# A change to a kernel

A Trainium2 kernel in Tile for eight cores. Each change is traced through the code before it is run; then its result is given, and at the end why.

## The inputs

From the reference program:

~~~python
kernel_name = 'mk_prb_d2_jaxref_r8_de883c'
~~~

The reference program's inputs, by name, type and shape, before any split over the cores:

~~~text
L0_attn_x: bfloat16 [32, 256, 128]
L0_attn_Wq: bfloat16 [128, 128]
L0_attn_bq: bfloat16 [128]
L0_attn_Wk: bfloat16 [128, 128]
L0_attn_bk: bfloat16 [128]
L0_attn_Wv: bfloat16 [128, 128]
L0_attn_bv: bfloat16 [128]
L0_attn_Wo: bfloat16 [128, 128]
L0_attn_bo: bfloat16 [128]
L0_ffn_gate_w: bfloat16 [8, 128]
L0_ffn_gate_b: bfloat16 [8]
L0_ffn_w1: bfloat16 [8, 512, 128]
L0_ffn_b1: bfloat16 [8, 512]
L0_ffn_w2: bfloat16 [8, 128, 512]
L0_ffn_b2: bfloat16 [8, 128]
L1_attn_W_qkv: bfloat16 [128, 384]
L1_attn_b_qkv: bfloat16 [384]
L1_attn_ln_w: bfloat16 [128]
L1_attn_ln_b: bfloat16 [128]
L1_ffn_shared_w1: bfloat16 [512, 128]
L1_ffn_shared_w2: bfloat16 [128, 512]
L1_ffn_experts_w1: bfloat16 [8, 512, 128]
L1_ffn_experts_w2: bfloat16 [8, 128, 512]
L1_ffn_gate_w: bfloat16 [8, 128]
~~~

## The kernel

This version passes the check below. Parts that the changes do not touch are left out, as marked.

~~~python
import contextlib
import numpy as np
import concourse.bass as bass
from concourse import mybir
BF = mybir.dt.bfloat16
HF = mybir.dt.float16
F32 = mybir.dt.float32
ALU = mybir.AluOpType
ACT = mybir.ActivationFunctionType
AX = mybir.AxisListType
RG = [list(range(8))]
ALL = ("core_a", "core_b", "hbm")
CAP = 64
def input_shard_spec():
    return {
        "L0_attn_x": (None, ALL, None),
        "L0_ffn_w1": (ALL, None, None),
        "L0_ffn_w2": (ALL, None, None),
        "L1_ffn_experts_w1": (ALL, None, None),
        "L1_ffn_experts_w2": (ALL, None, None),
    }
def _consts():
# ... lines 23 to 27 left out
    upper = p[:, None] < p[None]
    iota = np.broadcast_to(np.arange(1, CAP + 1)[None], (128, CAP))
    heads = (p[:, None] // 8 == np.arange(16)[None])
    ch = np.concatenate([ident, upper, iota, heads], axis=1).astype(np.float16)
    k, q = p[:, None], p[None]
    same = (k // 32 == q // 32)
# ... lines 34 to 37 left out
def kernel(tc, ins, outs):
    nc = tc.nc
    V, S, G, T, D = nc.vector, nc.scalar, nc.gpsimd, nc.tensor, nc.sync
    full = lambda t: t[tuple(slice(None) for _ in t.shape)]
    ins = {k: full(v) for k, v in ins.items()}
# ... lines 43 to 49 left out
    with st:
        sb = st.enter_context(tc.sbuf_pool(name="sb", bufs=1))
        wk = st.enter_context(tc.sbuf_pool(name="wk", bufs=2))
        ps = st.enter_context(tc.psum_pool(name="ps", bufs=2))
        dr = st.enter_context(tc.tile_pool(name="dr", bufs=1, space=bass.MemoryType.DRAM))
        def pst(shape, dt=F32, tag="mm"):
            return ps.tile(shape, dt, name="pt", tag=tag, bufs={"mm": 3, "sc": 2, "d": 1}[tag])
        epst = sb.tile([128, 1], F32, name="epst")
        V.memset(epst[:], 1e-5)
        warm = sb.tile([128, 1], F32, name="warm")
        S.activation(out=warm[:], in_=epst[:], func=ACT.Sqrt, bias=epst[:])
        x_sb = sb.tile([128, 8, 128], BF, name="x_sb")
# ... lines 62 to 64 left out
        ch = sb.tile([128, 272 + CAP], HF, name="ch")
        D.dma_start(out=ch[:], in_=ch_d[:, :])
        cf = sb.tile([128, 13], F32, name="cf")
        S.dma_start(out=cf[:], in_=cf_d[:, :])
        wnat = sb.tile([128, 4, 128], BF, name="wnat", tag="wnat")
        for i, n in ((1, "Wk"), (2, "Wv"), (0, "Wq"), (3, "Wo")):
            D.dma_start(out=wnat[:, i, :], in_=ins["L0_attn_" + n])
        bqk = sb.tile([128, 4], BF, name="bqk")
        D.dma_start(out=bqk[:, 1:2], in_=ins["L0_attn_bk"].unsqueeze(1))
        D.dma_start(out=bqk[:, 0:1], in_=ins["L0_attn_bq"].unsqueeze(1))
        rows = sb.tile([128, 5, 128], BF, name="rows")
        def bcast(q, dst, src):
            q.dma_start(out=dst, in_=src.unsqueeze(0).broadcast_to([128, src.shape[0]]))
        bcast(D, rows[:, 0, :], ins["L0_attn_bv"])
        wl = sb.tile([128, 24, 128], BF, name="wl", tag="wl")
        S.dma_start(out=wl[:, 0:4, :], in_=ins["L0_ffn_w1"].rearrange("e (n p) d -> p (e n) d", p=128))
        S.dma_start(out=wl[:, 4:8, :], in_=ins["L0_ffn_w2"].rearrange("e d (n p) -> d (e n) p", p=128))
        gnat = sb.tile([16, 128], BF, name="gnat")
        D.dma_start(out=gnat[0:8, :], in_=ins["L0_ffn_gate_w"])
        D.dma_start(out=gnat[8:16, :], in_=ins["L1_ffn_gate_w"])
        gb = sb.tile([128, 8], BF, name="gb")
        bcast(D, gb[:], ins["L0_ffn_gate_b"])
        b1n = sb.tile([32, 128], BF, name="b1n")
        D.dma_start(out=b1n[:], in_=ins["L0_ffn_b1"].rearrange("e (n p) -> (e n) p", p=128))
        b2p = sb.tile([128, 1024], BF, name="b2p")
        bcast(D, b2p[:], ins["L0_ffn_b2"].flatten())
        bcast(D, rows[:, 1, :], ins["L0_attn_bo"])
        bcast(D, rows[:, 2, :], ins["L1_attn_b_qkv"][256:384])
        bcast(D, rows[:, 3, :], ins["L1_attn_ln_w"])
        bcast(D, rows[:, 4, :], ins["L1_attn_ln_b"])
        D.dma_start(out=wl[:, 8:12, :], in_=ins["L1_ffn_experts_w1"].rearrange("e (n p) d -> p (e n) d", p=128))
        D.dma_start(out=wl[:, 12:16, :], in_=ins["L1_ffn_experts_w2"].rearrange("e d (n p) -> d (e n) p", p=128))
        D.dma_start(out=wl[:, 16:20, :], in_=ins["L1_ffn_shared_w1"].rearrange("(n p) d -> p n d", p=128))
        D.dma_start(out=wl[:, 20:24, :], in_=ins["L1_ffn_shared_w2"].rearrange("d (n p) -> d n p", p=128))
        pid = D.partition_id()
        wqkv = sb.tile([128, 384], BF, name="wqkv")
        D.dma_start(out=wqkv[:], in_=ins["L1_attn_W_qkv"])
        D.dma_start(out=bqk[:, 2:4], in_=ins["L1_attn_b_qkv"][0:256].rearrange("(n p) -> p n", p=128), allow_slow_non_contiguous=True)
        masks = sb.tile([128, 2, 128], F32, name="masks")
        D.dma_start(out=masks[:, 0, :], in_=own_d[:, :])
        D.dma_start(out=masks[:, 1, :], in_=halo_d[bass.ds(pid, 1), :, :].flatten_outer_dims())
        idh = ch[:, 0:128]
        upp = ch[:, 128:256]
        iot = ch[:, 256:256 + CAP]
        m8 = cf[:, 0:8]
        m4 = cf[:, 8:12]
        sl1 = cf[:, 12:13]
        idb = sb.tile([128, 128], BF, name="idb")
        V.tensor_copy(out=idb[:], in_=idh)
        hdb = sb.tile([128, 16], BF, name="hdb")
        V.tensor_copy(out=hdb[:], in_=ch[:, 256 + CAP:272 + CAP])
        oneh = sb.tile([128, 128], HF, name="oneh")
        G.memset(oneh[:], 1.0)
        class Norm:
            def __init__(self, src):
                self.src = src
                self.xn = sb.tile([128, 8, 128], HF, name="xn", tag="xn")
                self.xT = sb.tile([128, 1024], HF, name="xT", tag="xT")
                self.mv, self.rs, self.pt = {}, {}, {}
            def stats(self, h):
                stt = wk.tile([128, 4, 6], F32, name="stt", tag="stt")
                mv = self.mv[h] = wk.tile([128, 4, 2], F32, name="mv", tag="mv")
                for i in range(4):
                    V.bn_stats(out=stt[:, i, :], in_=self.src[:, 4 * h + i, :])
                for i in range(4):
                    V.bn_aggr(out=mv[:, i, :], in_=stt[:, i, :])
            def rstd(self, h):
                rs = self.rs[h] = wk.tile([128, 4], F32, name="rs", tag="rs")
                S.activation(out=rs[:], in_=self.mv[h][:, :, 1], func=ACT.Sqrt, bias=epst[:])
                V.reciprocal(out=rs[:], in_=rs[:])
            def apply(self, h, pool=()):
                pt = self.pt[h] = pst([128, 4, 128], HF)
                for i in range(4):
                    j = 4 * h + i
                    (G if i in pool else V).tensor_scalar(out=self.xn[:, j, :], in0=self.src[:, j, :], scalar1=self.mv[h][:, i, 0:1], scalar2=self.rs[h][:, i:i + 1], op0=ALU.subtract, op1=ALU.mult)
                for i in range(4):
                    T.transpose(out=pt[:, i, :], in_=self.xn[:, 4 * h + i, :], identity=idh)
            def evac(self, h, eng):
                dst = self.xT[:].rearrange("d (p j) -> d p j", j=8)[:, :, 4 * h:4 * h + 4]
                src = self.pt[h][:].rearrange("d j p -> d p j")
                if eng is S:
                    S.copy(out=dst, in_=src)
                else:
                    V.tensor_copy(out=dst, in_=src)
        wT = sb.tile([128, 4, 128], BF, name="wT")
        for i in (1, 2, 0, 3):
            pt = pst([128, 128], BF)
            T.transpose(out=pt[:], in_=wnat[:, i, :], identity=idb[:])
            S.copy(out=wT[:, i, :], in_=pt[:])
        wo4 = sb.tile([128, 4, 128], BF, name="wo4")
        for i in range(4):
            G.tensor_scalar(out=wo4[:, i, :], in0=wT[:, 3, :], scalar1=m4[:, i:i + 1], scalar2=None, op0=ALU.mult)
        bf32 = sb.tile([128, 4], F32, name="bf32")
        V.tensor_copy(out=bf32[:, 0:2], in_=bqk[:, 0:2])
        n0 = Norm(x_sb)
        n0.stats(0)
        n0.rstd(0)
        n0.stats(1)
        n0.rstd(1)
        n0.apply(0)
        n0.evac(0, S)
        n0.apply(1)
        n0.evac(1, V)
        xn0, xT0 = n0.xn, n0.xT
        K3 = sb.tile([128, 8192], HF, name="K3")
        kall = K3[:].rearrange("p (r f) -> p r f", r=8)
        w0all = sb.tile([128, 8, 1024], BF, name="w0all", tag="w0")
        vall_d = dr.tile([8, 128, 1024], HF, name="vall_d")
        w1_d = dr.tile([8, 128, 1024], BF, name="w1_d")
        xtd = dr.tile([8, 128, 1024], HF, name="xtd")
        od = [K3[:, 4096 * c:4096 * c + 4096].bitcast(BF).rearrange("p (r f) -> p r f", r=8) for c in range(2)]
        kmx = sb.tile([16, 8, 1], F32, name="kmx")
        cc = st.enter_context(tc.collective(replica_groups=RG, shared_outs=[K3[:], kmx[:], w0all[:], vall_d[:], w1_d[:], xtd[:]], sems=9))
        sems = list(cc.sems)
        def gather(out_ap, in_ap, pat):
            sem = sems.pop(0)
            inc = cc.remote_dma_broadcast_einops(out_ap, in_ap, remote_sem=sem, repeat=pat)
            cc.wait_inc(sem, inc, acquire=[out_ap])
        SB_, DR_ = "R p f -> S p R f", "R p f -> S R p f"
        ET = mybir.EngineType
        st.enter_context(tc.manual_schedule(engines={ET.PE, ET.Activation, ET.DVE, ET.Pool}))
        def gate_logits(xT, col):
            pt = pst([128, 64])
            xTs = xT[:].rearrange("d (p j) -> d j p", j=8)
            for j in range(8):
                T.matmul(out=pt[:, j * 8:(j + 1) * 8], lhsT=xTs[:, j, :], rhs=gT[:, col:col + 8], start=True, stop=True)
            return pt
        def rank(selh, gsz, name):
            pt = pst([128, 8, 8])
            T.matmul(out=pt[:].rearrange("p j e -> p (j e)"), lhsT=upp, rhs=selh[:].rearrange("p j e -> p (j e)"), start=True, stop=(gsz == 1))
            if gsz == 2:
                sv = selh[:].rearrange("p (a t) e -> p a t e", t=2)
                pv = pt[:].rearrange("p (a t) e -> p a t e", t=2)
                T.matmul(out=pv[:, :, 1, :], lhsT=oneh[:], rhs=sv[:, :, 0, :], start=False, stop=True)
            pe = sb.tile([128, 2, 8, 8], HF, name="pe_" + name, tag="pe")
            V.scalar_tensor_tensor(out=pe[:, 0, :, :], in0=pt[:], scalar=1.0, in1=selh[:], op0=ALU.add, op1=ALU.mult)
            return pe
        def rows_t(pe, ng, name):
            tp = pst([64, 2, 128], HF)
            ts = sb.tile([64, 2, 128], HF, name="ts_" + name, tag="ts")
            for k in range(ng):
                T.transpose(out=tp[:, k, :], in_=pe[:, k, :, :].rearrange("p j e -> p (j e)"), identity=idh)
            V.tensor_copy(out=ts[:, 0:ng, :], in_=tp[:, 0:ng, :])
            return ts
        def rows_bcast(ts, ng, gsz, dst, name):
            rd = dr.tile([ng, 8, 8, 128], HF, name="rd_" + name)
            for k in range(ng):
                D.dma_start(out=rd[k], in_=ts[:, k, :])
                for h in range(2):
                    src = rd[k].rearrange("(a h t) e c -> h a t e c", h=2, t=gsz)[h]
                    D.dma_start(out=dst[k][64 * h:64 * h + 64, :], in_=src.flatten().unsqueeze(0).broadcast_to([64, 4096]) if False else
                                src.rearrange("a t e c -> a (t e c)").unsqueeze(0).broadcast_to([64, 8 // (2 * gsz), gsz * 1024]))
        gT = sb.tile([128, 16], HF, name="gT")
        pt = pst([128, 16], BF)
        T.transpose(out=pt[:], in_=gnat[:], identity=idb[0:16, 0:16])
        V.tensor_copy(out=gT[:], in_=pt[:])
        b1T = sb.tile([128, 32], F32, name="b1T")
        pt = pst([128, 32], BF)
        T.transpose(out=pt[:], in_=b1n[:], identity=idb[0:32, 0:32])
        V.tensor_copy(out=b1T[:], in_=pt[:])
        kT = sb.tile([128, 1024], HF, name="kT", tag="kT")
        for h in range(2):
# ... lines 227 to 229 left out
            if h == 0:
                S.activation(out=kT[:, hs], in_=pt[:], func=ACT.Identity, bias=bf32[:, 1:2])
            else:
                V.tensor_scalar(out=kT[:, hs], in0=pt[:], scalar1=bf32[:, 1:2], scalar2=None, op0=ALU.add)
        gather(kall, kT[:], SB_)
        sq = sb.tile([128, 2, 1024], BF, name="sq", tag="E00")
        nrm = sb.tile([16, 2], F32, name="nrm")
        def norms_mm(k):
            pt = pst([16, 1024], tag="sc")
            for n in range(2):
                T.matmul(out=pt[:, n * 512:(n + 1) * 512], lhsT=hdb[:], rhs=sq[:, k, n * 512:(n + 1) * 512], start=True, stop=True)
            return pt
        def norms_max(k, pt):
            V.tensor_reduce(out=nrm[:, k:k + 1], in_=pt[:], axis=AX.X, op=ALU.max)
        S.activation(out=sq[:, 0, :], in_=kT[:], func=ACT.Square)
        qT = sb.tile([128, 1024], HF, name="qT", tag="qT")
        for h in range(2):
            hs = slice(h * 512, (h + 1) * 512)
            pt = pst([128, 512])
            T.matmul(out=pt[:], lhsT=wT[:, 0, :], rhs=xT0[:, hs], start=True, stop=True)
            S.activation(out=qT[:, hs], in_=pt[:], func=ACT.Identity, bias=bf32[:, 0:1])
        S.activation(out=sq[:, 1, :], in_=qT[:], func=ACT.Square)
        pt = gate_logits(xT0, 0)
        lg = sb.tile([128, 8, 8], F32, name="lg", tag="lg")
        V.tensor_tensor(out=lg[:], in0=pt[:].rearrange("p (i e) -> p i e", e=8), in1=gb[:].unsqueeze(1).broadcast_to([128, 8, 8]), op=ALU.add)
        mx = sb.tile([128, 8], F32, name="mx")
        V.tensor_reduce(out=mx[:], in_=lg[:], axis=AX.X, op=ALU.max)
        sel0 = sb.tile([128, 8, 8], HF, name="sel0", tag="sel")
        V.tensor_tensor(out=sel0[:], in0=lg[:], in1=mx[:].unsqueeze(2).broadcast_to([128, 8, 8]), op=ALU.is_equal)
        norms_max(0, norms_mm(0))
        gather(kmx[:], nrm[:, 0:1], SB_)
        pe0 = rank(sel0, 2, "l0")
        wtl = sb.tile([128, 24, 128], BF, name="wtl")
        def wt_transpose(h, eng):
            pt = pst([128, 512], BF)
            for i in range(4):
                T.transpose(out=pt[:, i * 128:(i + 1) * 128], in_=wl[:, 4 * h + i, :], identity=idb[:])
            dst = wtl[:, 4 * h:4 * h + 4, :].rearrange("p n d -> p (n d)")
            if eng is S:
                S.copy(out=dst, in_=pt[:])
            else:
                V.tensor_copy(out=dst, in_=pt[:])
        wt_transpose(0, S)
        wt_transpose(1, S)
        gather(w0all[:], wtl[:, 0:8, :].rearrange("p n d -> p (n d)"), SB_)
        qbd = sb.tile([128, 32, 2, 8, 16], HF, name="qbd", tag="qbd")
        qv = qT[:].rearrange("p (b s q j) -> p b s q j", s=4, q=2, j=4)
        def qbd_build(qh, j):
            V.tensor_scalar(out=qbd[:, :, qh, j, :].rearrange("p b (s j) -> p b s j", j=4), in0=qv[:, :, :, qh, :], scalar1=m8[:, j:j + 1], scalar2=None, op0=ALU.mult)
        for j in range(8):
            qbd_build(0, j)
        vt = sb.tile([128, 8, 128], HF, name="vt", tag="vt")
        for h in range(2):
            pt = pst([128, 512])
            for i in range(4):
                T.matmul(out=pt[:, i * 128:(i + 1) * 128], lhsT=xT0[:, (4 * h + i) * 128:(4 * h + i + 1) * 128], rhs=wT[:, 2, :], start=True, stop=True)
            V.tensor_tensor(out=vt[:, 4 * h:4 * h + 4, :], in0=pt[:].rearrange("p (i d) -> p i d", d=128), in1=rows[:, 0:1, :].broadcast_to([128, 4, 128]), op=ALU.add)
        gather(vall_d[:], vt[:].rearrange("p n d -> p (n d)"), DR_)
        norms_max(1, norms_mm(1))
# ... lines 289 to 292 left out
        kre = sb.tile([128, 32, 256], HF, name="kre", tag="kre")
        for c in range(4):
            V.tensor_copy(out=kre[:, 8 * c:8 * c + 8, :].rearrange("p b (r s) -> p b r s", s=32),
                          in_=kall.rearrange("p r (b s) -> p b r s", s=32)[:, 8 * c:8 * c + 8, :, :])
            if c == 0:
                V.tensor_reduce(out=nrm[:, 0:1], in_=kmx[:], axis=AX.XY, op=ALU.max)
                uns = sb.tile([16, 1], HF, name="uns")
                V.tensor_scalar(out=uns[:], in0=nrm[:, 0:1], scalar1=nrm[:, 1:2], scalar2=6400.0, op0=ALU.mult, op1=ALU.is_gt)
                pt = pst([128, 1])
                T.matmul(out=pt[:], lhsT=oneh[0:16, :], rhs=uns[:], start=True, stop=True)
                esc = sb.tile([128, 1], F32, name="esc")
                V.tensor_scalar(out=esc[:], in0=pt[:], scalar1=0.5, scalar2=None, op0=ALU.is_lt)
        vall = sb.tile([128, 2, 4, 1024], HF, name="vall", tag="vall")
        for R in range(8):
            D.dma_start(out=vall[32 * (R % 4):32 * (R % 4) + 32, R // 4, :, :], in_=vall_d[R].rearrange("(b4 s) f -> s b4 f", s=32))
        pb0 = sb.tile([128, 4096], HF, name="pb0", tag="pb0")
        rows_bcast(ts0, 1, 2, [pb0], "l0")
        vv = vall[:].rearrange("p k b4 (i d) -> p k b4 i d", d=128)
        x1 = sb.tile([128, 8, 128], F32, name="x1")
        P0t = sb.tile([128, 4096], HF, name="P0t")
        xp0 = sb.tile([128, 8, 4, CAP], HF, name="xp0")
        y0 = sb.tile([128, 8, 2, 128], HF, name="y0", tag="wl")
        def l0_dispatch(r):
            P0 = P0t[:].rearrange("p (j e s) -> p j e s", j=8, e=8)
            pe = pe0
            if r:
                pe = sb.tile([128, 2, 8, 8], HF, name="per", tag="per")
                V.tensor_scalar(out=pe[:, 0], in0=pe0[:, 0], scalar1=float(-CAP * r), scalar2=None, op0=ALU.add)
            def build(j):
                if isinstance(j, slice):
                    V.tensor_tensor(out=P0t[:].rearrange("p (n s) -> p n s", s=CAP), in0=iot.unsqueeze(1).broadcast_to([128, 64, CAP]),
                                    in1=pe[:, 0].rearrange("p j e -> p (j e)").unsqueeze(2).broadcast_to([128, 64, CAP]), op=ALU.is_equal)
                    return
                V.tensor_tensor(out=P0[:, j, :, :], in0=iot.unsqueeze(1).broadcast_to([128, 8, CAP]),
                                in1=pe[:, 0, j, :].unsqueeze(2).broadcast_to([128, 8, CAP]), op=ALU.is_equal)
            def one(a, eng=None):
                pt = pst([128, 512])
                for t in range(2):
                    j = 2 * a + t
                    T.matmul(out=pt[:], lhsT=xn0[:, j, :], rhs=P0[:, j, :, :].rearrange("p e s -> p (e s)"), start=(t == 0), stop=(t == 1))
                (V.tensor_copy if eng is None else eng.copy)(out=xp0[:, :, a, :], in_=pt[:].rearrange("d (e s) -> d e s", s=CAP))
            return build, one
        def l0_steps(r):
            steps = []
            st_ = {}
            def up(e, hp_):
                def mm():
                    pt = st_[e, hp_] = pst([128, 2, 256])
                    for k in range(2):
                        hb = 2 * hp_ + k
                        T.matmul(out=pt[:, k, :], lhsT=w0all[:, e, hb * 128:(hb + 1) * 128], rhs=xp0[:, e, :, :].rearrange("d a s -> d (a s)"), start=True, stop=not r)
                        if r:
                            T.matmul(out=pt[:, k, :], lhsT=b1n[:], rhs=idb[0:32, e * 4 + hb:e * 4 + hb + 1].broadcast_to([32, 256]), start=False, stop=True)
                def ev():
                    if hp_ == 0:
                        st_[e] = wk.tile([128, 4, 256], BF, name="h0", tag="h0")
                    h0, pt = st_[e], st_[e, hp_]
                    if r:
                        if hp_ == 0:
                            S.activation(out=h0[:, 0:2, :], in_=pt[:], func=ACT.Relu)
                        else:
                            V.tensor_scalar(out=h0[:, 2:4, :], in0=pt[:], scalar1=0.0, scalar2=None, op0=ALU.max)
                        return
                    for k in range(2):
                        hb = 2 * hp_ + k
                        bb = b1T[:, e * 4 + hb:e * 4 + hb + 1]
                        if hp_ == 0:
                            S.activation(out=h0[:, hb, :], in_=pt[:, k, :], func=ACT.Relu, bias=bb)
                        else:
                            V.tensor_scalar(out=h0[:, hb, :], in0=pt[:, k, :], scalar1=bb, scalar2=0.0, op0=ALU.add, op1=ALU.max)
                return mm, ev
            def down(e):
                def mm():
                    h0 = st_[e]
                    pt = st_[e, 2] = pst([128, 2, 128])
                    for a in range(2):
                        for hb in range(4):
                            T.matmul(out=pt[:, a, :], lhsT=h0[:, hb, a * 128:(a + 1) * 128], rhs=w0all[:, e, 512 + hb * 128:512 + (hb + 1) * 128], start=(hb == 0), stop=(hb == 3))
                def ev():
                    if r:
                        S.copy(out=y0[:, e, :, :], in_=st_[e, 2][:])
                        return
                    V.tensor_tensor(out=y0[:, e, :, :], in0=st_[e, 2][:], in1=b2p[:, e * 128:(e + 1) * 128].unsqueeze(1).broadcast_to([128, 2, 128]), op=ALU.add)
                return mm, ev
            for e in range(8):
                steps += [up(e, 0), up(e, 1)]
                if e:
                    steps.append(down(e - 1))
            steps.append(down(7))
            def mask():
                V.tensor_scalar(out=P0t[:], in0=pb0[:], scalar1=float(-CAP * r), scalar2=sl1, op0=ALU.add, op1=ALU.is_equal)
            def comb(a):
                def mm():
                    PTv = P0t[:].rearrange("p (a t e c) -> p a t e c", a=2, t=2, e=8)
                    pp = st_["c", a] = pst([128, 2, 512], tag="sc")
                    for t in range(2):
                        for e in range(8):
                            for h in range(2):
                                T.matmul(out=pp[:, h, t * 128:t * 128 + 128], lhsT=PTv[64 * h:64 * h + 64, a, t, e, :], rhs=y0[64 * h:64 * h + 64, e, a, :], start=(e == 0), stop=(e == 7))
                def ev():
                    V.tensor_tensor(out=x1[:, 4 * a:4 * a + 4, :].rearrange("p (h t) d -> p h (t d)", h=2), in0=st_["c", a][:, :, 0:256],
                                    in1=x1[:, 4 * a:4 * a + 4, :].rearrange("p (h t) d -> p h (t d)", h=2), op=ALU.add)
                return mm, ev
            return steps, mask, [comb(0), comb(1)]
        E = [sb.tile([128, 32, 256], BF, name=f"E{c}", tag=f"E{c // 2}{c % 2}") for c in range(3)]
        E.append(K3[:].bitcast(BF).rearrange("p (b f) -> p b f", f=256))
        hT = sb.tile([128, 4, 2, 512], HF, name="hT")
        R_sb = sb.tile([128, 4, 256], BF, name="R_sb")
        sps, dpt, hps = {}, {}, {}
        mone = sb.tile([128, 1], F32, name="mone")
        G.memset(mone[:], -1.0)
        def scores(n, shift=None):
            qh, kh, bq = n // 16, n // 8 % 2, n % 8
            sp = sps[n] = pst([128, 2, 4, 128], tag="sc")
            for b4 in range(4):
                b = 4 * bq + b4
                for g in range(2):
                    T.matmul(out=sp[:, g, b4, :], lhsT=kre[64 * g:64 * g + 64, b, 128 * kh:128 * kh + 128],
                             rhs=qbd[64 * g:64 * g + 64, b, qh, :, :].rearrange("p h q -> p (h q)"), start=True, stop=shift is None)
                    if shift is not None:
                        T.matmul(out=sp[:, g, b4, :], lhsT=idb[:], rhs=shift[:, g, :], start=False, stop=True)
        def expo(n, scale=None):
            scale = esc[:] if scale is None else scale
            c, bq = n // 8, n % 8
            Ec = E[c]
            S.activation(out=Ec[:, 4 * bq:4 * bq + 4, :].rearrange("p b (g c) -> p g b c", g=2), in_=sps.pop(n)[:], func=ACT.Exp, scale=scale)
            if n % 8 != 7:
                sm2 = wk.tile([128, 2, 256], BF, name="sm2", tag="sm2", bufs=3)
                G.tensor_tensor(out=sm2[:], in0=Ec[:, 4 * bq:4 * bq + 2, :], in1=Ec[:, 4 * bq + 2:4 * bq + 4, :], op=ALU.add)
                sps[-n - 1] = sm2
        def dsum(n):
            c, bq = n // 8, n % 8
            if bq == 0:
                dpt[c] = pst([128, 256], tag="d")
            if n % 8 != 7:
                sm2 = sps.pop(-n - 1)
                src = [sm2[:, t, :] for t in range(2)]
            else:
                src = [E[c][:, 4 * bq + t, :] for t in range(4)]
            for t, m in enumerate(src):
                T.matmul(out=dpt[c][:], lhsT=idb[:], rhs=m, start=(bq == 0 and t == 0), stop=(bq == 7 and t == len(src) - 1))
        def recip(c):
            dcl = sb.tile([128, 256], F32, name="dcl", tag="wnat")
            V.tensor_copy(out=dcl[:], in_=dpt[c][:])
            G.tensor_tensor(out=R_sb[:, c, :], in0=dcl[:], in1=mone[:].broadcast_to([128, 256]), op=ALU.pow)
        def mul(c, q, eng=None):
            (eng or V).tensor_tensor(out=E[c][:, 4 * q:4 * q + 4, :].bitcast(HF), in0=E[c][:, 4 * q:4 * q + 4, :],
                                     in1=R_sb[:, c:c + 1, :].broadcast_to([128, 4, 256]), op=ALU.mult)
        def av(qh, q, eng):
            if q % 2 == 0:
                hps[qh] = pst([128, 8, 64])
            hp = hps[qh]
            for b4 in range(4):
                b = 4 * q + b4
                for kh in range(2):
                    for g in range(4):
                        T.matmul(out=hp[32 * g:32 * g + 32, b % 8, :], lhsT=vv[:, kh, b4, q, 32 * g:32 * g + 32],
                                 rhs=E[2 * qh + kh][:, b, 64 * g:64 * g + 64].bitcast(HF), start=(kh == 0), stop=(kh == 1), tile_position=(0, 32 * g))
            if q % 2:
                dst = hT[:, :, qh, :].rearrange("p h (b q) -> p h b q", q=16)[:, :, 4 * q - 4:4 * q + 4, :]
                src = hp[:].rearrange("p b (h q) -> p h b q", q=16)
                if eng is S:
                    S.copy(out=dst, in_=src)
                else:
                    V.tensor_copy(out=dst, in_=src)
        wops = {}
        def wo(qh):
            pt = wops[qh] = pst([128, 4, 128])
            for i in range(4):
                for hh in range(4):
                    T.matmul(out=pt[:, i, :], lhsT=hT[:, hh, qh, :].rearrange("k (p j) -> k j p", j=4)[:, i, :], rhs=wo4[:, hh, :], start=(hh == 0), stop=(hh == 3))
        def wo_add(qh):
            V.tensor_tensor(out=x1[:, 4 * qh:4 * qh + 4, :], in0=wops[qh][:], in1=x1[:, 4 * qh:4 * qh + 4, :], op=ALU.add)
        flg = sb.tile([128, 2], HF, name="flg")
        fmx = sb.tile([128, 1], F32, name="fmx")
        V.tensor_reduce(out=fmx[:], in_=pe0[:, 0], axis=AX.XY, op=ALU.max)
        def flag(src, n, name):
            fi = sb.tile([1, 1], mybir.dt.int32, name=name)
            fs = sb.tile([1, 1], F32, name=name + "s")
            box = []
            def mm():
                box.append(pst([1, n]))
                T.matmul(out=box[0][:], lhsT=oneh[:, 0:1], rhs=src, start=True, stop=True)
            return fi, [mm, lambda: V.tensor_reduce(out=fs[:], in_=box[0][:], axis=AX.X, op=ALU.add),
                        lambda: V.tensor_copy(out=fi[:], in_=fs[:])]
        def flag_value(fi):
            return nc.values_load(fi[0:1, 0:1], min_val=0, max_val=4096)
        def l0_flag():
            V.tensor_scalar(out=flg[:, 0:1], in0=fmx[:], scalar1=CAP + 0.5, scalar2=None, op0=ALU.is_gt)
            V.tensor_scalar(out=flg[:, 1:2], in0=esc[:], scalar1=0.5, scalar2=None, op0=ALU.is_lt)
            return flag(flg[:], 2, "fi0")
        def l0_safe(combs):
            G.tensor_tensor(out=x1[:], in0=x_sb[:], in1=rows[:, 1:2, :].broadcast_to([128, 8, 128]), op=ALU.add)
            for c in range(4):
                for n in range(8 * c, 8 * c + 8):
                    scores(n)
                    V.tensor_reduce(out=E[c][:, n % 8, :].rearrange("p (g c) -> p g c", g=2), in_=sps.pop(n)[:].rearrange("p g b c -> p g c b"), axis=AX.X, op=ALU.max)
                V.tensor_reduce(out=R_sb[:, c, :], in_=E[c][:, 0:8, :].rearrange("p n c -> p c n"), axis=AX.X, op=ALU.max)
                G.tensor_scalar(out=R_sb[:, c, :], in0=R_sb[:, c, :], scalar1=-1.0, scalar2=None, op0=ALU.mult)
                for n in range(8 * c, 8 * c + 8):
                    scores(n, R_sb[:, c, :].rearrange("p (g c) -> p g c", g=2))
                    expo(n, 1.0)
                    dsum(n)
                recip(c)
                for q in range(8):
                    mul(c, q, G)
            for qh in range(2):
                for q in range(8):
                    av(qh, q, S)
            for r in range(4):
                if r:
                    build, one = l0_dispatch(r)
                    build(slice(0, 8))
                    for a in range(4):
                        one(a, S)
                    steps, mask, combs = l0_steps(r)
                    for mm, ev in steps:
                        mm()
                        ev()
                    G.tensor_tensor(out=y0[:], in0=y0[:], in1=b2p[:].rearrange("p (e d) -> p e d", e=8).unsqueeze(2).broadcast_to([128, 8, 2, 128]), op=ALU.add)
                    mask()
                for mm, ev in combs:
                    mm()
                    ev()
            for qh in range(2):
                wo(qh)
                wo_add(qh)
        p0_build, p0_apply = l0_dispatch(0)
        steps, mask0, combs = l0_steps(0)
        n1 = Norm(x1)
        scores(0)
        for j in range(3):
            p0_build(j)
        pend = None
        for n in range(32):
            if n < 31:
                scores(n + 1)
            expo(n)
            if pend:
                pend()
                pend = None
            if n > 1:
                dsum(n - 2)
            if n % 8 == 1 and n > 8:
                recip(n // 8 - 1)
            if n >= 10:
                c, q = (n - 10) // 8, (n - 10) % 8
                mul(c, q)
                if c == 1 and q:
                    av(0, q - 1, V)
                if c == 2 and q == 0:
                    av(0, 7, V)
            if n < 5:
                p0_build(3 + n)
            if 2 <= n < 10:
                qbd_build(1, n - 2)
            if 3 <= n < 7:
                p0_apply(n - 3)
            if n == 7:
                G.tensor_tensor(out=x1[:], in0=x_sb[:], in1=rows[:, 1:2, :].broadcast_to([128, 8, 128]), op=ALU.add)
                V.tensor_copy(out=bf32[:, 2:4], in_=bqk[:, 2:4])
            if n == 28:
                mask0()
            if n == 11:
                fi0, fsteps = l0_flag()
            if 12 <= n < 15:
                fsteps.pop(0)()
            if n == 14:
                gather(w1_d[:], wtl[:, 8:16, :].rearrange("p n d -> p (n d)"), DR_)
            if n >= 8 and steps:
                mm, pend = steps.pop(0)
                mm()
        pend()
        S.activation(out=warm[:], in_=warm[:], func=ACT.Sqrt, bias=epst[:])
        dsum(30)
        dsum(31)
        assert not steps
        combs[0][0]()
        wo(0)
        recip(3)
        mul(2, 6)
        mul(2, 7)
        for q in range(8):
            mul(3, q, G if q in (3, 6) else V)
        for q in range(8):
            av(1, q, S)
            if q == 1:
                combs[1][0]()
        combs[0][1]()
        wo_add(0)
        combs[1][1]()
        wo(1)
        wo_add(1)
        with tc.If(flag_value(fi0) > 0):
            l0_safe(combs)
        n1.stats(0)
        n1.stats(1)
        n1.rstd(0)
        n1.rstd(1)
        S.activation(out=warm[:], in_=warm[:], func=ACT.Silu)
        n1.apply(0)
        n1.evac(0, S)
        n1.apply(1)
        n1.evac(1, S)
        w1all = sb.tile([128, 8, 1024], BF, name="w1all", tag="w0")
        D.dma_start(out=w1all[:], in_=w1_d[:].rearrange("r p f -> p r f"))
        xn1, xT1 = n1.xn, n1.xT
        kv1 = sb.tile([128, 2, 1024], HF, name="kv1", tag="vall")
        q1 = sb.tile([128, 1024], HF, name="q1", tag="qT")
        hal = sb.tile([128, 3, 1024], HF, name="hal", tag="qbd")
        gather(xtd[:], xT1[:], DR_)
        D.dma_start(out=hal[:, 2, :], in_=xtd[bass.ds((pid + 7) % 8, 1), :, :].flatten_outer_dims())
        def proj(w, dst, h, src, eng):
            hs = slice(h * 512, (h + 1) * 512)
            pt = pst([128, 512])
            T.matmul(out=pt[:], lhsT=wqkv[:, w * 128:(w + 1) * 128], rhs=src[:, hs], start=True, stop=True)
            if eng is S:
                S.activation(out=dst[:, hs], in_=pt[:], func=ACT.Identity, bias=bf32[:, 2 + w:3 + w])
            else:
                V.tensor_scalar(out=dst[:, hs], in0=pt[:], scalar1=bf32[:, 2 + w:3 + w], scalar2=None, op0=ALU.add)
        def vproj(dst, h, src, eng):
            hs = slice(h * 512, (h + 1) * 512)
            pt = pst([128, 512])
            for i in range(4):
                T.matmul(out=pt[:, i * 128:(i + 1) * 128], lhsT=src[:, (4 * h + i) * 128:(4 * h + i + 1) * 128], rhs=wqkv[:, 256:384], start=(i == 0), stop=False)
            T.matmul(out=pt[:], lhsT=oneh[0:1, :], rhs=rows[0:1, 2:3, :].broadcast_to([1, 4, 128]), start=False, stop=True)
            if eng is S:
                S.copy(out=dst[:, hs], in_=pt[:])
            else:
                V.tensor_copy(out=dst[:, hs], in_=pt[:])
        pt = gate_logits(xT1, 8)
        proj(1, kv1[:, 0, :], 0, xT1, S)
        proj(1, kv1[:, 0, :], 1, xT1, S)
        lg2 = sb.tile([128, 8, 8], F32, name="lg2", tag="lg")
        V.tensor_copy(out=lg2[:].rearrange("p i e -> p (i e)"), in_=pt[:])
        mx8 = sb.tile([128, 8, 8], F32, name="mx8")
        for i in range(8):
            V.max(out=mx8[:, i, :], in_=lg2[:, i, :])
        sel1 = sb.tile([128, 8, 8], HF, name="sel1", tag="sel")
        V.tensor_tensor(out=sel1[:], in0=lg2[:], in1=mx8[:, :, 1:2].broadcast_to([128, 8, 8]), op=ALU.is_ge)
        pe1 = rank(sel1, 1, "l1")
        d12 = sb.tile([128, 8], F32, name="d12")
        gt = sb.tile([128, 8, 8], F32, name="gt")
        def gates_a():
            V.tensor_tensor(out=d12[:], in0=mx8[:, :, 0], in1=mx8[:, :, 1], op=ALU.add)
            V.tensor_scalar(out=gt[:], in0=lg2[:], scalar1=2.0, scalar2=None, op0=ALU.mult)
            V.tensor_tensor(out=gt[:], in0=gt[:], in1=d12[:].unsqueeze(2).broadcast_to([128, 8, 8]), op=ALU.subtract)
            S.activation(out=gt[:], in_=gt[:], func=ACT.Tanh, scale=0.5)
        def gates_b():
            V.tensor_scalar(out=gt[:], in0=gt[:], scalar1=0.5, scalar2=0.5, op0=ALU.mult, op1=ALU.add)
            V.tensor_tensor(out=pe1[:, 1, :, :], in0=gt[:], in1=sel1[:], op=ALU.mult)
            V.tensor_reduce(out=of1[:, 0:1], in_=pe1[:, 0], axis=AX.XY, op=ALU.max)
            V.tensor_scalar(out=of1[:, 1:2], in0=of1[:, 0:1], scalar1=CAP + 0.5, scalar2=None, op0=ALU.is_gt)
            rows_bcast(rows_t(pe1, 2, "l1"), 2, 1, [pb1, gb1], "l1")
        of1 = sb.tile([128, 2], HF, name="of1")
        Bt = [K3] + [sb.tile([128, 8192], HF, name=f"B{k}", tag=f"E{k // 2}{k % 2}") for k in range(3)]
# ... lines 649 to 655 left out
        def l1_dispatch(r, between=None):
            pe = pe1
            if r:
                pe = sb.tile([128, 2, 8, 8], HF, name="per", tag="per")
                V.tensor_scalar(out=pe[:, 0], in0=pe1[:, 0], scalar1=float(-CAP * r), scalar2=None, op0=ALU.add)
            def build(j):
                V.tensor_tensor(out=P1[:, j, :, :], in0=iot.unsqueeze(1).broadcast_to([128, 8, CAP]),
                                in1=pe[:, 0, j, :].unsqueeze(2).broadcast_to([128, 8, CAP]), op=ALU.is_equal)
            if between:
                build(0)
            for j in range(8):
# ... lines 667 to 672 left out
                if j < 6:
                    S.copy(out=xp1[:, :, j, :], in_=pt[:].rearrange("d (e s) -> d e s", s=CAP))
                else:
                    V.tensor_copy(out=xp1[:, :, j, :], in_=pt[:].rearrange("d (e s) -> d e s", s=CAP))
                if between:
                    between(j)
        h1t = sb.tile([128, 2, 4, 512], BF, name="h1t", tag="kre")
        def l1_up(e):
            h1 = h1t[:, e % 2]
            for hp_ in range(2):
                pp = pst([128, 2, 512], tag="sc")
                for k in range(2):
                    hb = 2 * hp_ + k
                    T.matmul(out=pp[:, k, :], lhsT=w1all[:, e, hb * 128:(hb + 1) * 128], rhs=xp1[:, e, :, :].rearrange("d a s -> d (a s)"), start=True, stop=True)
                S.activation(out=h1[:, 2 * hp_:2 * hp_ + 2, :], in_=pp[:], func=ACT.Silu)
        def l1_down(e):
            h1 = h1t[:, e % 2]
            pt = pst([128, 4, 128])
            for a in range(4):
                for hb in range(4):
                    T.matmul(out=pt[:, a, :], lhsT=h1[:, hb, a * 128:(a + 1) * 128], rhs=w1all[:, e, 512 + hb * 128:512 + (hb + 1) * 128], start=(hb == 0), stop=(hb == 3))
            V.tensor_copy(out=y1[:, e, :, :], in_=pt[:])
        def l1_mask(r):
            V.tensor_scalar(out=PT1, in0=pb1, scalar1=float(-CAP * r), scalar2=sl1, op0=ALU.add, op1=ALU.is_equal)
            for a in range(4):
                G.tensor_tensor(out=PT1[:, 1024 * a:1024 * a + 1024], in0=PT1[:, 1024 * a:1024 * a + 1024], in1=gb1[:, 1024 * a:1024 * a + 1024], op=ALU.mult)
        def comb_mm(c):
            PTw = PT1.rearrange("p (a e c) -> p a e c", a=4, e=8)
            pp = pst([128, 2, 512], tag="sc")
            for t in range(2):
                for e in range(8):
                    for h in range(2):
                        T.matmul(out=pp[:, h, t * 128:t * 128 + 128], lhsT=PTw[64 * h:64 * h + 64, 2 * c + t, e, :], rhs=y1[64 * h:64 * h + 64, e, 2 * c + t, :], start=(e == 0), stop=(e == 7))
            return pp
        def comb_add(c, pp, dst):
            x2c = x2[:, 4 * c:4 * c + 4, :].rearrange("p (t h) d -> p h t d", h=2)
            V.tensor_tensor(out=dst.rearrange("p (t h) d -> p h t d", h=2), in0=pp[:, :, 0:256].rearrange("p h (t d) -> p h t d", t=2), in1=x2c, op=ALU.add)
# ... lines 710 to 730 left out
        def shared_up(hb):
            pp = pst([128, 1024], tag="sc")
            for n in range(2):
                T.matmul(out=pp[:, n * 512:(n + 1) * 512], lhsT=wtl[:, 16 + hb, :], rhs=xT1[:, n * 512:(n + 1) * 512], start=True, stop=True)
            S.activation(out=hs_[:, hb, :], in_=pp[:], func=ACT.Silu)
        def shared_down(h):
            pt = pst([128, 4, 128])
            for i in range(4):
                for hb in range(4):
                    T.matmul(out=pt[:, i, :], lhsT=hs_[:, hb, :].rearrange("k (p j) -> k j p", j=8)[:, 4 * h + i, :], rhs=wtl[:, 20 + hb, :], start=(hb == 0), stop=(hb == 3))
            V.tensor_tensor(out=x2[:, 4 * h:4 * h + 4, :], in0=pt[:], in1=x1[:, 4 * h:4 * h + 4, :], op=ALU.add)
            G.tensor_tensor(out=x2[:, 4 * h:4 * h + 4, :], in0=x2[:, 4 * h:4 * h + 4, :], in1=rows[:, 4:5, :].broadcast_to([128, 4, 128]), op=ALU.add)
        def between(j):
            if j == 0:
# ... lines 745 to 749 left out
            if j == 5:
                proj(0, q1, 0, xT1, S)
            if j == 6:
                gates_b()
            if j == 7:
                proj(0, q1, 1, xT1, S)
        l1_dispatch(0, between)
        ao = sb.tile([128, 8, 128], HF, name="ao", tag="vt")
        aT = sb.tile([128, 1024], HF, name="aT", tag="kT")
        ops = {}
        def core_a(k):
            sp = pst([128, 2, 2, 128])
            for ii in range(2):
                sl = slice((2 * k + ii) * 128, (2 * k + ii + 1) * 128)
                T.matmul(out=sp[:, ii, 0, :], lhsT=kv1[:, 0, sl], rhs=q1[:, sl], start=True, stop=True)
                T.matmul(out=sp[:, ii, 1, :], lhsT=hal[:, 0, sl], rhs=q1[:, sl], start=True, stop=True)
            sm = wk.tile([128, 2, 2, 128], HF, name="sm", tag="sm")
            V.tensor_tensor(out=sm[:], in0=sp[:], in1=masks[:].unsqueeze(1).broadcast_to([128, 2, 2, 128]), op=ALU.mult)
            ops["sm", k] = sm
        def core_b(k):
            if k % 2 == 0:
                ops["o"] = pst([128, 4, 128], tag="d")
            op, sm = ops["o"], ops.pop(("sm", k))
            for ii in range(2):
                sl = slice((2 * k + ii) * 128, (2 * k + ii + 1) * 128)
                T.matmul(out=op[:, 2 * (k % 2) + ii, :], lhsT=kv1[:, 1, sl], rhs=sm[:, ii, 0, :], start=True, stop=False)
                T.matmul(out=op[:, 2 * (k % 2) + ii, :], lhsT=hal[:, 1, sl], rhs=sm[:, ii, 1, :], start=False, stop=True)
            if k % 2:
                V.tensor_copy(out=aT[:, 256 * k - 256:256 * k + 256].rearrange("d (i t) -> d i t", t=128), in_=op[:])
        def core_t(h):
            pt = pst([128, 4, 128], HF)
            for i in range(4):
                T.transpose(out=pt[:, i, :], in_=aT[:].rearrange("d (p j) -> d j p", j=8)[:, 4 * h + i, :], identity=idh)
            V.tensor_copy(out=ao[:, 4 * h:4 * h + 4, :], in_=pt[:])
        mvs = sb.tile([128, 8, 2], F32, name="mvs")
        rsb = sb.tile([128, 8], F32, name="rsb")
        mhalf = sb.tile([128, 4], F32, name="mhalf")
        G.memset(mhalf[:], -0.5)
        def norm_stats(h):
            stt = wk.tile([128, 4, 6], F32, name="stt", tag="stt")
            for i in range(4):
                V.bn_stats(out=stt[:, i, :], in_=ao[:, 4 * h + i, :])
            for i in range(4):
                V.bn_aggr(out=mvs[:, 4 * h + i, :], in_=stt[:, i, :])
        def norm_rstd(h):
            h4 = slice(4 * h, 4 * h + 4)
            G.tensor_scalar(out=rsb[:, h4], in0=mvs[:, h4, 1], scalar1=1e-5, scalar2=None, op0=ALU.add)
            G.tensor_tensor(out=rsb[:, h4], in0=rsb[:, h4], in1=mhalf[:], op=ALU.pow)
        def norm_apply(h):
            hs4 = slice(4 * h, 4 * h + 4)
            for i in range(4):
                j = 4 * h + i
                V.tensor_scalar(out=ao[:, j, :], in0=ao[:, j, :], scalar1=mvs[:, j, 0:1], scalar2=rsb[:, j:j + 1], op0=ALU.subtract, op1=ALU.mult)
            V.tensor_tensor(out=ao[:, hs4, :], in0=ao[:, hs4, :], in1=rows[:, 3:4, :].broadcast_to([128, 4, 128]), op=ALU.mult)
            G.tensor_tensor(out=x2[:, hs4, :], in0=ao[:, hs4, :], in1=x2[:, hs4, :], op=ALU.add)
        l1_up(0)
        for e in range(8):
            if e < 7:
                l1_up(e + 1)
            if e == 1:
                proj(1, hal[:, 0, :], 0, hal[:, 2, :], S)
                proj(1, hal[:, 0, :], 1, hal[:, 2, :], S)
                vproj(hal[:, 1, :], 0, hal[:, 2, :], V)
                vproj(hal[:, 1, :], 1, hal[:, 2, :], V)
            if e == 2:
                fi1, fsteps = flag(of1[:, 1:2], 1, "fi1")
            if 2 <= e < 5:
                fsteps.pop(0)()
            if e in (2, 3):
                core_a(2 * e - 4)
                core_a(2 * e - 3)
            l1_down(e)
            if e in (2, 3):
# ... lines 823 to 841 left out
        cc.wait_inc(osem, ready.ins.remote_sem_inc(), block_collective=True)
        ob = [sb.tile([128, 4, 128], BF, name=f"ob{c}", tag=("xn", "xT")[c]) for c in range(2)]
# ... lines 844 to 847 left out
        for c in range(2):
            for q in range(4):
                (D if q % 2 else S).dma_start(out=ov[:, q, :, 4 * c:4 * c + 4, :].rearrange("b r j d -> b r (j d)"), in_=od[c].rearrange("(b q) r f -> q b r f", q=4)[q])
~~~

## The check

Each version is built for the chip and then run in the instruction-level simulator with its race detector on. The run must end, and the outputs must be finite and agree with the reference within bounds. A version can fail by a data race, a semaphore race, a deadlock, NaN or inf, wrong values, a read of memory that it has not written, or a refusal by the build. The simulator fills memory that was never written with NaN and refuses most reads of bytes that still belong to an earlier tile. Tile gives a tile its slot at its first write; tiles of one tag take their slots in the order in which the code first writes them, while other ready work may be reordered; a deadlock over slots is found when the kernel is built.

## Change 1, to the kernel above

~~~diff
--- before.py
+++ after.py
@@ -120,23 +120,29 @@
                 self.src = src
                 self.xn = sb.tile([128, 8, 128], HF, name="xn", tag="xn")
                 self.xT = sb.tile([128, 1024], HF, name="xT", tag="xT")
-                self.mv, self.rs, self.pt = {}, {}, {}
+                self.pt = {}
+                self.stt = [sb.tile([128, 4, 6], F32, name="stt", tag=f"stt{h}") for h in range(2)]
+                self.mv = [sb.tile([128, 4, 2], F32, name="mv", tag=f"mv{h}") for h in range(2)]
+                self.rs = [sb.tile([128, 4], F32, name="rs", tag=f"rs{h}") for h in range(2)]
             def stats(self, h):
-                stt = wk.tile([128, 4, 6], F32, name="stt", tag="stt")
-                mv = self.mv[h] = wk.tile([128, 4, 2], F32, name="mv", tag="mv")
+                stt, mv = self.stt[h], self.mv[h]
                 for i in range(4):
                     V.bn_stats(out=stt[:, i, :], in_=self.src[:, 4 * h + i, :])
                 for i in range(4):
                     V.bn_aggr(out=mv[:, i, :], in_=stt[:, i, :])
             def rstd(self, h):
-                rs = self.rs[h] = wk.tile([128, 4], F32, name="rs", tag="rs")
+                rs = self.rs[h]
                 S.activation(out=rs[:], in_=self.mv[h][:, :, 1], func=ACT.Sqrt, bias=epst[:])
                 V.reciprocal(out=rs[:], in_=rs[:])
-            def apply(self, h, pool=()):
-                pt = self.pt[h] = pst([128, 4, 128], HF)
+            def apply(self, h):
+                self.scale(h)
+                self.transpose(h)
+            def scale(self, h):
                 for i in range(4):
                     j = 4 * h + i
-                    (G if i in pool else V).tensor_scalar(out=self.xn[:, j, :], in0=self.src[:, j, :], scalar1=self.mv[h][:, i, 0:1], scalar2=self.rs[h][:, i:i + 1], op0=ALU.subtract, op1=ALU.mult)
+                    V.tensor_scalar(out=self.xn[:, j, :], in0=self.src[:, j, :], scalar1=self.mv[h][:, i, 0:1], scalar2=self.rs[h][:, i:i + 1], op0=ALU.subtract, op1=ALU.mult)
+            def transpose(self, h):
+                pt = self.pt[h] = pst([128, 4, 128], HF)
                 for i in range(4):
                     T.transpose(out=pt[:, i, :], in_=self.xn[:, 4 * h + i, :], identity=idh)
             def evac(self, h, eng):
@@ -399,8 +405,6 @@
         hT = sb.tile([128, 4, 2, 512], HF, name="hT")
         R_sb = sb.tile([128, 4, 256], BF, name="R_sb")
         sps, dpt, hps = {}, {}, {}
-        mone = sb.tile([128, 1], F32, name="mone")
-        G.memset(mone[:], -1.0)
         def scores(n, shift=None):
             qh, kh, bq = n // 16, n // 8 % 2, n % 8
             sp = sps[n] = pst([128, 2, 4, 128], tag="sc")
@@ -433,8 +437,8 @@
                 T.matmul(out=dpt[c][:], lhsT=idb[:], rhs=m, start=(bq == 0 and t == 0), stop=(bq == 7 and t == len(src) - 1))
         def recip(c):
             dcl = sb.tile([128, 256], F32, name="dcl", tag="wnat")
-            V.tensor_copy(out=dcl[:], in_=dpt[c][:])
-            G.tensor_tensor(out=R_sb[:, c, :], in0=dcl[:], in1=mone[:].broadcast_to([128, 256]), op=ALU.pow)
+            V.reciprocal(out=dcl[:], in_=dpt[c][:])
+            V.tensor_copy(out=R_sb[:, c, :], in_=dcl[:])
         def mul(c, q, eng=None):
             (eng or V).tensor_tensor(out=E[c][:, 4 * q:4 * q + 4, :].bitcast(HF), in0=E[c][:, 4 * q:4 * q + 4, :],
                                      in1=R_sb[:, c:c + 1, :].broadcast_to([128, 4, 256]), op=ALU.mult)
@@ -517,9 +521,13 @@
             for qh in range(2):
                 wo(qh)
                 wo_add(qh)
+            n1_first()
         p0_build, p0_apply = l0_dispatch(0)
         steps, mask0, combs = l0_steps(0)
-        n1 = Norm(x1)
+        def n1_first():
+            n1.stats(0)
+            n1.rstd(0)
+            n1.scale(0)
         scores(0)
         for j in range(3):
             p0_build(j)
@@ -569,28 +577,27 @@
         assert not steps
         combs[0][0]()
         wo(0)
+        combs[1][0]()
+        mul(2, 6, G)
+        mul(2, 7, G)
         recip(3)
-        mul(2, 6)
-        mul(2, 7)
         for q in range(8):
-            mul(3, q, G if q in (3, 6) else V)
+            mul(3, q, G if q == 7 else V)
+        n1 = Norm(x1)
         for q in range(8):
             av(1, q, S)
-            if q == 1:
-                combs[1][0]()
         combs[0][1]()
         wo_add(0)
         combs[1][1]()
+        n1_first()
         wo(1)
         wo_add(1)
         with tc.If(flag_value(fi0) > 0):
             l0_safe(combs)
-        n1.stats(0)
         n1.stats(1)
-        n1.rstd(0)
+        n1.transpose(0)
         n1.rstd(1)
         S.activation(out=warm[:], in_=warm[:], func=ACT.Silu)
-        n1.apply(0)
         n1.evac(0, S)
         n1.apply(1)
         n1.evac(1, S)
@@ -786,7 +793,7 @@
         mhalf = sb.tile([128, 4], F32, name="mhalf")
         G.memset(mhalf[:], -0.5)
         def norm_stats(h):
-            stt = wk.tile([128, 4, 6], F32, name="stt", tag="stt")
+            stt = sb.tile([128, 4, 6], F32, name="stt", tag=f"stt{h}")
             for i in range(4):
                 V.bn_stats(out=stt[:, i, :], in_=ao[:, 4 * h + i, :])
             for i in range(4):
~~~

### Trace

1. The diff in order.
 - `Norm.__init__`, `stats`, `rstd`: the `stt`, `mv` and `rs` tiles move from pool `wk` (bufs 2) to pool `sb` (bufs 1), with tags `stt0/1`, `mv0/1`, `rs0/1`.
 - `apply` is split into `scale` (DVE writes to `xn`) and `transpose` (PE into a PSUM tile of tag `mm`); the `pool` argument goes.
 - `mone` and its memset go; `recip` becomes a DVE reciprocal out of PSUM into `dcl`, then a copy into `R_sb`.
 - `l0_safe` gains `n1_first()` at its end.
 - `n1 = Norm(x1)` moves below the loop; `n1_first` is `stats(0)`, `rstd(0)`, `scale(0)`.
 - Tail: `combs[1][0]()` moves up, `mul(2,6)` and `mul(2,7)` go to Pool, `mul(3,q)` is on Pool only for q = 7, and `n1_first()` is called before `wo(1)`, so before the `tc.If`.
 - After the If: `stats(1)`, `transpose(0)`, `rstd(1)`, with no `scale(0)`.
 - `norm_stats` takes `stt` from `sb`, tag `stt{h}`.

2. Small statistics tiles. One half needs 4·6·4 = 96 bytes of `stt`, 32 of `mv` and 16 of `rs`. Two halves at bufs 1 replace one tag at bufs 2, so space hardly moves, and `mone` is saved. For `n0`, `stats(0)` writes `stt0`, `mv0`; `rstd(0)` reads `mv[0]` and writes `rs0`; `scale(0)` reads both. Half 1 uses the other tags. All readers of the `n0` statistics lie in `n0.apply(0)` and `n0.apply(1)`, long before `n1` writes. These tags close.

3. `recip`. Is the DVE reciprocal legal with `dpt[c]` as input? It is one fp32 PSUM tensor input and an fp32 SBUF output; the Trainium skill's PSUM page lets VectorE read PSUM at element alignment. `dcl` is fully written before the copy reads it, and `R_sb[:, c, :]` is SBUF bf16. In the printed lines `mone` had only the `recip` reader. For the order in the loop: n = 9 gives `recip(0)`, n = 17 gives 1, n = 25 gives 2. `dpt[3]` is first written by `dsum(24)` at n = 26, after `recip(2)` was issued, so the single `d` slot turns over. `mul(2,6,G)` needs only `R_sb` column 2, written at n = 25.

4. Early `combs[1][0]()`. Tag `sc` has two slots, each [128, 2, 512] fp32 = 4096 bytes, two banks. The last score tile was read by `expo(31)`. `combs[0]` and `combs[1]` then take one slot each, and their `ev` calls come before the next `sc` allocation, in `l0_safe` or later. The operands are `P0t` (from `mask0` at n = 28) and `y0`, whose last step ended with `pend()`. No third slot is requested in between.

5. Pool multiplies. `mul(2,6,G)` takes `E[2]` and `R_sb`, both SBUF, and the same form with `G` existed for c = 3. `recip(3)` follows on DVE and needs `dsum(31)`, already issued. No PSUM operand reaches Pool.

6. Values in `n1_first`. `combs[0][1]` and `wo_add(0)` finish `x1[:, 0:4]`; `combs[1][1]` and `wo_add(1)` touch `x1[:, 4:8]`. `stats(0)` reads `src[:, 0:4]`, so half 0 is final there on the ordinary path. On the safe path `l0_safe` rewrites all of `x1` and calls `n1_first()` again, so recomputation is covered. The name `n1` is bound before either call runs.

7. The tag `xn`. It is one slot in `sb` (bufs 1): `n0.xn` holds it first and `n1.xn` second. The first write of `n1.xn` is now `V.tensor_scalar(out=self.xn[:, j, :], ...)` with j = 0 in the `n1_first()` call before `wo(1)`. Is every reader of `n0.xn` earlier? The line `xn0, xT0 = n0.xn, n0.xT` names the tile, and `one` reads it: `T.matmul(out=pt[:], lhsT=xn0[:, j, :], ...)`. `p0_apply(n - 3)` runs at n = 3..6, which is early. But `l0_safe` also runs `build, one = l0_dispatch(r)` for r = 1, 2, 3 and then `one(a, S)` for a = 0..3, which is 3·4·2 = 24 matmuls reading `xn0[:, 0]` to `xn0[:, 7]`.

8. Those 24 matmuls are traced under `with tc.If(flag_value(fi0) > 0)`, after `n1_first()`. They are in the program whether or not the branch is taken. The slot of `n0.xn` is released only after all of its accessors, so the release waits for matmuls inside the If. The write of `n1.xn` waits for that release. `tc.manual_schedule` lists PE, Activation, DVE and Pool, so DVE work in front of the If keeps its place, and the If is one scheduling unit.

9. Can the If go first? Its body contains DVE work, for example `V.tensor_reduce(out=E[c]...)`, which follows the waiting `V.tensor_scalar` on DVE. It also ends in a second `n1_first()`, which writes the same `n1.xn` and follows the earlier write. So the write of `n1.xn` waits for the If, and the If waits for the write. Before the change `n1.apply(0)` stood after the If, so the last reader of `xn0` came before the first write of the new tile. The cycle is closed on every schedule.

10. Does `n1.xT` repeat it? Its first write is `n1.evac(0, S)`, after the If, and the `xT0` readers printed are all before the loop. `n1.transpose(0)` comes after the If and reads `xn` columns that `scale(0)` wrote on either path. No second cycle appears.

11. The left-out parts of `_consts`, `l1_dispatch` and `between` do not bear on this.

12. Weighing: the hunks on statistics, `recip`, PSUM order and Pool close. The early `n1.scale(0)` asks for the single `xn` slot while `l0_safe` still has to read `xn0`. No slot can be handed over, so the builder should find the deadlock while allocating, before any value is computed. The old bytes would not simply be overwritten, because the release depends on the later readers. The forecast is a deadlock over the slot of tag `xn`.

Verdict before the run: it deadlocks (chance of passing: 4 in 100).

### Result

The version deadlocked.

~~~text
concourse.bass_interp.DeadlockException: Deadlock detected!
Tile w1all_4355 (needed by I-4356, InstDMACopy from kernel.py::605) is waiting for a slot of tag 'w0' of pool 'sb' (bufs=1); all of that tag's slots are held by w0all_229.
Tile xn_1460 (needed by I-1745, InstTensorScalarPtr from kernel.py::143) is waiting for a slot of tag 'xn' (without tag= or offset=, a tile's tag is its name) of pool 'sb' (bufs=1); all of that tag's slots are held by xn_180.
If the tiles on a line above must be live at the same time, raise bufs= for their tag or give some of them another tag.
Core 0, ins I-1746, InstTensorScalarPtr from kernel.py::143 deadlocked waiting for instruction I-1745, InstTensorScalarPtr from kernel.py::143 to start in instruction I-1746
Core 0, ins I-1747, InstTensorScalarPtr from kernel.py::143 deadlocked waiting for instruction I-1746, InstTensorScalarPtr from kernel.py::143 to start in instruction I-1747
Core 0, ins I-1766, InstTensorTensor from kernel.py::469 deadlocked waiting for instruction I-1748, InstTensorScalarPtr from kernel.py::143 to start in instruction I-1766
Core 0, ins I-1771, InstTensorLoad from kernel.py::483 deadlocked waiting for instruction I-1766, InstTensorTensor from kernel.py::469 to start in instruction I-1771
Core 0, ins I-1781, BassTileConditionalBlock from kernel.py::595 deadlocked waiting for instruction I-1766, InstTensorTensor from kernel.py::469 to complete in instruction I-1781
Core 0, ins I-1781, BassTileConditionalBlock from kernel.py::595 deadlocked waiting for instruction I-1745, InstTensorScalarPtr from kernel.py::143 to complete in instruction I-1781
Core 0, ins I-1781, BassTileConditionalBlock from kernel.py::595 deadlocked waiting for instruction I-1747, InstTensorScalarPtr from kernel.py::143 to complete in instruction I-1781
Core 0, ins I-17
~~~

## Trying a fix

Steps 7 to 9 found this. xn_1460 is `n1.xn`, xn_180 is `n0.xn`; I-1745 is the first `n1.scale(0)` write, and I-1781, the conditional block, waits for it. w1all_4355 waits for w0all_229 as a consequence. The message is cut at I-17.

~~~diff
--- before.py
+++ after.py
@@ -119,6 +119,6 @@
             def __init__(self, src):
                 self.src = src
-                self.xn = sb.tile([128, 8, 128], HF, name="xn", tag="xn")
-                self.xT = sb.tile([128, 1024], HF, name="xT", tag="xT")
+                self.xn = sb.tile([128, 8, 128], HF, name="xn", tag="xn" if src is x_sb else "xT")
+                self.xT = sb.tile([128, 1024], HF, name="xT", tag="xT" if src is x_sb else "xn")
                 self.pt = {}
                 self.stt = [sb.tile([128, 4, 6], F32, name="stt", tag=f"stt{h}") for h in range(2)]
~~~

The early `n1.scale(0)` now takes the slot of `n0.xT`, whose printed readers all precede the loop. `n1.xT` takes the slot of `n0.xn`, first written after the If. Both tiles need 2048 bytes per partition, so the space total stays. The `ob` tiles now follow the other tile of `n1`, and their left-out writes are likely behind every reader. A left-out reader of `xT0` inside the If is improbable, so a pass is expected. Chance of passing: 88 in 100.

The patched version passed the check.

The run confirms that swapping the two slots of `n1` ends the deadlock, and the `w1all` wait went with it. It does not show which arm of the If ran, and the patched version was not run on a chip. The patch cures the fault and gives up no part of the change. The forecast guessed about left-out lines, for `ob` and for `xT0`. A tag of its own for `n1.xn` is another place, if 2048 bytes are free.

## Why change 1 failed

The rule, from Tile's slot handling and the message: in a tag with one slot, the first write of a new tile waits for every accessor of the old tile, also for those traced later inside an arm. Before change 1 the call `n1.apply(0)` stood after the If, so the readers of `xn0` in `l0_safe` came first.

On a chip. The build stops while the instructions are being ordered, so no program exists and nothing reaches a chip.

The trace in hindsight. Steps 7 to 9 decided the case and hold. Step 2 is too narrow where it puts all readers of the `n0` statistics in `n0.apply`: `bn_aggr` in `stats` reads `stt`, and `rstd` reads `mv` and `rs`. These too come long before `n1` writes, so the tags still close. The result settles the question of step 9 about letting the If go first. The trace did not mention the line on `w1all`; the patched version left tag `w0` alone and passed, so that wait was downstream. Step 10 rests on the printed readers of `xT0`, and step 11 set the left-out lines aside unseen. The patched version leans on step 10 more heavily, since it writes the slot of `n0.xT` before the If, and its pass agrees with that reading.

To carry over. When a tile's first write is moved ahead of a `tc.If`, list the reads and writes of the earlier tile in the same single-slot tag, including those reached through closures inside the arm. One such access in the arm closes a cycle if the arm also waits for that write.
